# A change to a kernel

A Trainium2 kernel in raw Bass. Each change is traced through the code before it is run; then its result is given, and at the end why.

## The inputs

The reference program's inputs, by name, type and shape:

~~~text
x: float32 [3125, 128]
src: int32 [103125]
dst: int32 [103125]
edge_attr_32: float32 [103125, 32]
L0_gnn_Wq: float32 [256, 128]
L0_gnn_bq: float32 [256]
L0_gnn_Wk: float32 [256, 128]
L0_gnn_bk: float32 [256]
L0_gnn_Wv: float32 [256, 128]
L0_gnn_bv: float32 [256]
L0_gnn_We: float32 [256, 32]
L0_gnn_Wskip: float32 [128, 128]
L0_gnn_bskip: float32 [128]
L0_gnn_ln1_g: float32 [128]
L0_gnn_ln1_b: float32 [128]
L0_gnn_W1: float32 [256, 128]
L0_gnn_b1: float32 [256]
L0_gnn_W2: float32 [128, 256]
L0_gnn_b2: float32 [128]
L0_gnn_ln2_g: float32 [128]
L0_gnn_ln2_b: float32 [128]
L1_gnn_W0: float32 [128, 256]
L1_gnn_as0: float32 [4, 64]
L1_gnn_ad0: float32 [4, 64]
L1_gnn_b0: float32 [256]
L1_gnn_W1: float32 [256, 256]
L1_gnn_as1: float32 [4, 64]
L1_gnn_ad1: float32 [4, 64]
L1_gnn_b1: float32 [256]
L1_gnn_W2: float32 [256, 128]
L1_gnn_as2: float32 [4, 32]
L1_gnn_ad2: float32 [4, 32]
L1_gnn_b2: float32 [128]
L2_gnn_base_w_src: float32 [128, 128]
L2_gnn_spline_w_src: float32 [128, 128, 11]
L2_gnn_base_w_dst: float32 [128, 128]
L2_gnn_spline_w_dst: float32 [128, 128, 11]
L2_gnn_double_attn: float32 [1, 4, 32]
L2_gnn_bias: float32 [128]
L2_gnn_prelu_a: float32 []
L3_gnn_Wq: float32 [4, 128, 32]
L3_gnn_Wk: float32 [4, 128, 32]
L3_gnn_Wv: float32 [4, 128, 32]
~~~

## The kernel

This version passes the check below. Parts that the changes do not touch are left out, as marked.

~~~python
from contextlib import ExitStack
import numpy as np
import concourse.bass as bass
from concourse import mybir
F32 = mybir.dt.float32
I32 = mybir.dt.int32
BF16 = mybir.dt.bfloat16
ALU = mybir.AluOpType
ACT = mybir.ActivationFunctionType
X = mybir.AxisListType.X
P = 128
N = 3125
E = 103125
EROWS = -(-E // P)
NB = -(-N // P)
NP_ = NB * P
NO_NODE = 8191
G = 5
NG = NB // G
NEG = -1e30
LOW = -1e38
NEG_SLOPE = 0.2
GE = 2 * P
CT = 24
GC = CT // 2
NGR = (E + NB * (GE - 1)) // GE
SIZES = [GC] * 34 + [7, 6, 6]
NCH = len(SIZES)
BASE = [sum(SIZES[:k]) for k in range(NCH + 1)]
SHORT = [k for k in range(NCH) if SIZES[k] < GC]
FULL = SHORT[0]
RG = 6
RB = 2
QK = 4
# ... lines 35 to 49 left out
    def sb(self, name, shape, dt=F32, stack=None):
        return (stack or self.keep).enter_context(self.nc.sbuf_tensor(name, shape, dt))
    def dram(self, name, shape, dt=F32):
        return self.nc.dram_tensor(name, shape, dt, kind="Internal").ap()
class Phase:
# ... lines 55 to 64 left out
    def sb(self, name, shape, dt=F32):
        return self.stack.enter_context(self.nc.sbuf_tensor(f"{self.name}_{name}", shape, dt))
    def ps(self, name, shape, dt=F32):
        return self.stack.enter_context(self.nc.psum_tensor(f"{self.name}_{name}", shape, dt))
# ... lines 69 to 76 left out
class Chain:
    def __init__(self, eng, sem, steps=None):
        self.eng, self.sem, self.steps, self.k, self.base, self.first = eng, sem, steps, 0, 0, steps is None
        self.fixed = steps is not None
    def begin(self, i):
        if self.fixed:
            assert self.k in (0, self.steps), self.k
            self.base = i * self.steps
        elif isinstance(i, int):
            self.base, self.first = 0, True
        else:
            if self.first:
                self.steps = self.k
            self.base, self.first = i * self.steps, False
        self.k = 0
    def link(self, ins):
        self.k += 1
        ins.then_inc(self.sem, 1)
        self.eng.wait_ge(self.sem, self.base + self.k)
def loop(eng, n, body):
    body(0)
    if n > 1:
        with eng.Fori(1, n) as i:
            body(i)
def reuse(eng, sem, i, per_step=1):
    if not (isinstance(i, int) and i == 0):
        eng.wait_ge(sem, i * per_step)
def behind(eng, sem, value):
    if not (isinstance(value, int) and value <= 0):
        eng.wait_ge(sem, value)
def bcast(ap, shape, axis):
    return ap.unsqueeze(axis).to_broadcast(shape)
def prepare(c, T, x_in, heads_in, dst_rows, pairs, W, table):
    nc = c.nc
    ph = Phase(c, "prep")
# ... lines 112 to 121 left out
    before = ph.sb("before", [NB, 1])
# ... lines 123 to 127 left out
    begin = ph.sb("begin", [NB, 1])
# ... lines 129 to 148 left out
    srcf = ph.sb("srcf", [P, QK, GE])
    rel_b = ph.sb("rel_b", [P, QK, GE], BF16)
    newf = ph.sb("newf", [P, QK, GE + 1])
    penf = ph.sb("penf", [P, QK, GE + 1])
# ... lines 153 to 159 stand in the diff
    d_meta = c.dram("d_meta", [QN, 6])
    def cols(tab, half):
        return tab.rearrange("p (q u) -> p q u", u=2)[:, :, half]
    with nc.Block() as block:
        @block.gpsimd
        def _(g):
            g.iota(i_col[:], [[P, 1]], base=0, channel_multiplier=1).then_inc(s("iotas"), 1)
            g.iota(i_blk[:], [[P, 1]], base=0, channel_multiplier=P).then_inc(s("iotas"), 1)
            g.iota(i_row[:], [[1, P]], base=0, channel_multiplier=0).then_inc(s("iotas"), 1)
            g.iota(i_grp[:], [[P, QK]], base=0, channel_multiplier=1).then_inc(s("iotas"), 1)
# ... lines 170 to 175 left out
            g.indirect_dma_start(out=row_i[:], out_offset=None, in_=dst_rows[:, :],
                                 in_offset=bass.IndirectOffsetOnAxis(ap=tile_i[:], axis=0)
# ... lines 178 to 184 left out
        def _(sp):
# ... lines 186 to 194 left out
            rows = d_pen.rearrange("(k q u) e -> u q k e", k=QK, u=2)
            for u in range(2):
                sp.dma_start(rows[u], penf[:, :, u * P:u * P + P + 1]).then_inc(s("pen_out"), 16)
# ... lines 198 to 201 left out
            for h in range(4):
                sp.dma_start(T.pen[h * ROW:h * ROW + CT, 0:FULL, :],
                             d_pen[0:FULL * CT, :].rearrange("(c t) e -> t c e", t=CT)).then_inc(s("pen_in"), 16)
                for k in SHORT:
                    sp.dma_start(T.pen[h * ROW:h * ROW + 2 * SIZES[k], k, :],
                                 d_pen[2 * BASE[k]:2 * BASE[k + 1], :]).then_inc(s("pen_in"), 16)
            sp.wait_ge(s("meta_out"), 16)
            sp.dma_start(meta_row[:], d_meta.rearrange("q o -> (q o)").unsqueeze(0)).then_inc(s("meta_in"), 16)
            sp.wait_ge(s("pen_in"), 64 * (1 + len(SHORT)))
# ... lines 211 to 214 left out
        def _(pe):
# ... lines 216 to 225 left out
                        pe.wait_ge(s("cols"), 2 * n + u - 2)
                    for k in range(QK):
                        last = pe.transpose(pt[:, bank, k * P:(k + 1) * P], of[:, k, u * P:(u + 1) * P], T.ident[:])
                    last.then_inc(s("cols_ps"), 1)
# ... lines 230 to 236 stand in the diff
        def _(v):
            ch = Chain(v, s("dve"))
            ch.begin(0)
            v.memset(T.xs[:, NB - 1, :], 0.0).then_inc(s("x_pad"), 1)
            v.memset(T.ones[:], 1.0)
            v.memset(T.one[:], 1.0)
            v.memset(one25[:], 1.0)
            v.memset(T.pent[:], LOW)
            v.wait_ge(s("iotas"), 4)
            v.tensor_copy(j128[:], i_blk[:])
            v.tensor_copy(T.iota[:], i_row[:])
# ... lines 248 to 262 left out
            v.tensor_copy(beginB[:], begin[:].to_broadcast([NB, P])).then_inc(s("beginB"), 1)
# ... lines 264 to 286 left out
            v.nop(nofuse=True).then_inc(s("meta"), 1)
# ... lines 288 to 293 left out
            v.tensor_tensor(relf[:], dstf[:, :, 1:GE + 1], bcast(blk128[:], [P, QK, GE], 2), ALU.subtract
# ... lines 295 to 299 left out
            v.tensor_scalar(penf[:], newf[:], LOW, None, ALU.mult).then_inc(s("penf"), 1)
            v.tensor_scalar(later, newf[:, :, 0:GE], 0.0, NEG, ALU.is_equal, ALU.mult).then_inc(s("later"), 1)
            v.wait_ge(s("penf"), 1)
            for u in range(2):
                v.tensor_reduce(meta[:, :, 2 + u], penf[:, :, u * P:u * P + P], X, ALU.min).then_inc(s("meta"), 1)
                v.tensor_reduce(meta[:, :, 4 + u], penf[:, :, u * P + 1:u * P + P + 1], X, ALU.min
                                ).then_inc(s("meta"), 1)
            for n, tab in enumerate((T.rel, T.src, T.flag)):
                for u in range(2):
                    v.wait_ge(s("cols_ps"), 2 * n + u + 1)
                    v.tensor_copy(cols(tab[:], u), pt[:, 5 + (2 * n + u) % 3, :]).then_inc(s("cols"), 1)
# ... lines 311 to 322 stand in the diff
                v.tensor_copy(T.pent[:, 0:FULL, d, at:CT + at].rearrange("p c (g u) -> p c g u", u=2), whole)
                for k in SHORT:
                    n = 2 * SIZES[k]
# ... lines 326 to 332 stand in the diff
        @block.scalar
        def _(a):
            for i in range(NG):
# ... lines 336 to 338 left out
def message_pass(c, T, name, kind, H, C, W, F, table, nd, acc, attr=None, att=None, ring=None, own_to=None):
    nc = c.nc
    ph = Phase(c, name)
    s = ph.sem
    gat, conv, dot, gatv2 = [kind == k for k in ("gat", "conv", "dot", "gatv2")]
    HT = H * ROW
    kept = ring
    ring = ph.sb("ring", [P, RING, CT, W]) if kept is None else kept.rearrange("p (r t) w -> p r t w", r=RING)
# ... lines 347 to 351 left out
    EXB, SCB = {"gat": (2, 4), "conv": (2, 3), "dot": (3, 3), "gatv2": (3, 3)}[kind]
    ixb = ph.sb("ixb", [P, RING, CT], I32)
    lg = ph.sb("lg", [P, RING if conv else 1, HT])
    shrink = ph.sb("shrink", [P, H])
    ex_ps = ph.ps("ex_ps", [P, 4 if conv else EXB, 512])
    sc_ps = ph.ps("sc_ps", [P, SCB, 512])
    mx_ps = ph.ps("mx_ps", [P, 512])
    if not conv:
        off = ph.sb("off", [P, 2, 2, P], BF16)
    if gatv2:
        z = ph.sb("z", [P, 2, 2, F])
        raw = ph.sb("raw", [P, H * CT])
        inval = ph.sb("inval", [P, CT])
# ... lines 365 to 371 stand in the diff
        fwd, bwd, whole = [ph.sb(n, [HT, P]) for n in ("fwd", "bwd", "whole")]
        runs = ph.sb("runs", [1, 2, HT + 1])
        into = ph.sb("into", [HT, 2])
# ... lines 375 to 378 left out
        row_of = lambda d: mx_ps[0:1, ROWS + d * HT:ROWS + (d + 1) * HT]
    by_head = lambda ap: ap.rearrange("p (h t) -> p h t", h=H)
    tiles_of = lambda ap: by_head(ap)[:, :, 0:CT]
    if gat:
        ex_sum = ph.sb("ex_sum", [P, CT, 8])
        sums = ph.sb("sums", [P, HT])
# ... lines 385 to 400 left out
    with nc.Block() as block:
        @block.gpsimd
        def _(gp):
            for ch in range(NCH):
                r = ch % RING
                gp.wait_ge(s("ix"), ch + 1)
                for g in range(SIZES[ch]):
                    if ch >= RING:
                        gp.wait_ge(s("scat"), BASE[ch - RING] + g + 1)
                    gp.nop(nofuse=True)
                    for u in range(2):
                        t = 2 * g + u
                        width = P if conv else W
                        gp.indirect_dma_start(out=ring[:, r, t, 0:width], out_offset=None, in_=table[:, :],
                                              in_offset=bass.IndirectOffsetOnAxis(ap=ixb[:, r, t:t + 1], axis=0)
                                              ).then_inc(s(f"got{r * GC + g}"), 16)
        @block.sync
        def _(sp):
            def landed(ch):
                for g in range(SIZES[ch]):
                    sp.wait_ge(s(f"got{ch % RING * GC + g}"), 32 * (ch // RING) + 32)
                sp.nop(nofuse=True).then_inc(s("chunk_in"), 1)
# ... lines 423 to 427 left out
            def attributes(ch, r, g):
                n = BASE[ch] + g
                first = sp.value_load(T.e0[0:1, bass.ds(n, 1)], min_val=0, max_val=E)
                if ch >= RING:
                    sp.wait_ge(s("scat"), BASE[ch - RING] + g + 1)
                sp.dma_start(ring[:, r, 2 * g:2 * g + 2, P:P + 32],
                             attr[bass.ds(first, GE), :].rearrange("(u p) f -> p u f", p=P)
                             ).then_inc(s(f"attr_in{r * GC + g}"), 16)
            def own_rows(i, to):
                sp.dma_start(to[:, i * G:(i + 1) * G, :], rows_of(table, i)).then_inc(s("own_in"), 16)
# ... lines 438 to 450 left out
            if kept is not None:
                for i in range(NG):
                    sp.wait_ge(s("scat"), BASE[NCH - RING + ((i + 1) * G - 1) // CT + 1])
# ... lines 454 to 463 left out
        def _(v):
# ... lines 465 to 471 left out
            def logits(i, r, g, use, at):
                n = BASE[i] + g
                if conv and at == 0:
                    v.wait_ge(s(f"got{r * GC + g}"), 32 * use + 32)
                    v.wait_ge(s(f"attr_in{r * GC + g}"), 16 * use + 16)
# ... lines 477 to 485 left out
                if dot:
                    val = prod[:, n % 2]
                    if at == 0:
                        v.wait_ge(s(f"got{r * GC + g}"), 32 * use + 32)
# ... lines 490 to 495 left out
                    if at == 1:
# ... lines 497 to 499 left out
                        v.tensor_reduce(tiles_of(raw).rearrange("p h t -> p t h")[:, 2 * g:2 * g + 2, :],
                                        val.rearrange("p u (h c) -> p u h c", h=H), X, ALU.add).then_inc(s("logits"), 1)
                if gatv2:
                    val = z[:, n % 2].rearrange("p u (h c) -> p u h c", h=H)
                    if at == 0:
                        v.wait_ge(s(f"got{r * GC + g}"), 32 * use + 32)
# ... lines 506 to 522 left out
            def messages(i, r, g):
# ... lines 524 to 527 left out
                rows = ring[:, r, 2 * g:2 * g + 2, :]
                if gatv2:
                    rows = rows.rearrange("p u (h c) -> p u h c", h=H)
                    val = rows[:, :, :, 0:C]
                    v.tensor_tensor(val, val, rows[:, :, :, C:].to_broadcast([P, 2, H, C]), ALU.mult
                                    ).then_inc(s("msg"), 1)
                    return
                val = rows[:, :, W - F:].rearrange("p u (h c) -> p u h c", h=H)[:, :, :, 0:C + 1]
                w = tiles_of(p_sb[:, r, :]).rearrange("p h t -> p t h")[:, 2 * g:2 * g + 2, :]
                v.tensor_tensor(val, val, bcast(w, [P, 2, H, C + 1], 3), ALU.mult).then_inc(s("msg"), 1)
            def add(i, g):
                m = BASE[i] + g
                block_of = v.value_load(T.blk[0:1, bass.ds(m, 1)], min_val=0, max_val=NB - 1)
                v.wait_ge(s("scat"), m + 1)
                v.nop(nofuse=True)
                v.wait_ge(s("added"), m + SCB)
                here = acc[:, bass.ds(block_of, 1), :].rearrange("p o f -> p (o f)")
# ... lines 545 to 557 stand in the diff
            def node_maxima(ch, r, at):
                base = leaky[:] if gat else lg[:, r if conv else 0, :]
                v_T = mx_ps[0:HT, V_T:V_T + P]
                ct = 2 * SIZES[ch]
                if at == -1:
                    mc.begin(ch)
                    if ct < CT:
                        for of in [leaky[:], own[:]] if gat else []:
                            v.memset(by_head(of)[:, :, ct:CT], LOW)
                        v.memset(by_head(lg[:, r if conv else 0, :])[:, :, ct:CT], LOW).then_inc(s("short"), 1)
                        v.wait_ge(s("short"), ch - FULL + 1)
                    if gat:
                        v.wait_ge(s("chunk_in"), ch + 1)
                        v.wait_ge(s("ex"), BASE[ch + 1])
                        v.nop(nofuse=True)
                        halves = [(0, 2, 12)] if ct == CT else [(b, 1, min(12, ct - 12 * b)) for b in range(-(-ct // 12))]
                        for b, n, k in halves:
                            last = v.tensor_reduce(ex_sum[:, 12 * b:12 * b + n * k, :].rearrange("p (b t) k -> p b t k", b=n),
                                                   ex_ps[:, b:b + n, 0:24 * k].rearrange("p b (t k j) -> p b t k j", k=8, j=3),
                                                   X, ALU.add)
# ... lines 578 to 587 left out
                    if dot:
                        v.wait_ge(s("logits"), BASE[ch + 1])
# ... lines 590 to 592 left out
                if at == 1:
# ... lines 594 to 596 left out
                    v.tensor_tensor_scan(fwd[:], pen[:, 0:P], v_T, LOW, ALU.add, ALU.max).then_inc(s("ends"), 1)
# ... lines 598 to 614 left out
                if at == 7:
# ... lines 616 to 618 left out
                    if gat:
                        v.tensor_tensor(low_own[:], own[:], maxima, ALU.subtract).then_inc(s("low"), 1)
                    v.tensor_tensor(low[:], base, maxima, ALU.subtract).then_inc(s("low"), 1)
# ... lines 622 to 630 left out
            def all_maximum(ch, at):
                if at == -1:
                    mc.begin(ch)
                    ct = 2 * SIZES[ch]
                    mc.link(v.tensor_scalar(inval[:, 0:ct], T.rel[:, bass.ds(2 * BASE[ch], ct)], P - 0.5, NEG,
                                            ALU.is_gt, ALU.mult))
                    v.wait_ge(s("logits"), BASE[ch + 1])
                    behind(v, s("p"), ch)
                    v.nop(nofuse=True)
                    mc.link(v.tensor_tensor(lg[:, 0, 0:H * ct].rearrange("p (t h) -> p t h", h=H),
                                            raw[:, 0:H * ct].rearrange("p (t h) -> p t h", h=H),
                                            bcast(inval[:, 0:ct], [P, ct, H], 2), ALU.add))
                    v.tensor_reduce(top1[:], lg[:, 0, 0:H * ct], X, ALU.max).then_inc(s("by_v"), 1)
                if at == 1:
                    v.wait_ge(s("v_T"), ch + 1)
                    mc.link(v.tensor_reduce(most[:, 2:3], mx_ps[0:1, 0:P], X, ALU.max))
                    mc.link(v.tensor_tensor(most[:, 1:2], most[:, 0:1], most[:, 2:3], ALU.max))
                    mc.link(v.tensor_tensor(delta[:, 1:2], most[:, 0:1], most[:, 1:2], ALU.subtract))
                    mc.link(v.tensor_copy(most[:, 0:1], most[:, 1:2]))
                    v.tensor_scalar(delta[:, 0:1], most[:, 1:2], -1.0, None, ALU.mult).then_inc(s("delta"), 1)
# ... lines 651 to 657 stand in the diff
                summed = SIZES[i - 2] if sums_ else 0
                if conv and sums_:
                    one_hot(i - 2, 0)
                if maxima:
                    part(-1)
                for g in range(GC):
# ... lines 664 to 686 left out
            v.memset(acc, 0.0).then_inc(s("added"), SCB)
            if conv:
                v.memset(ring[:, :, :, W - 1:W], 1.0)
            if gatv2:
                v.memset(most[:], LOW).then_inc(s("blank"), 1)
            else:
                v.memset(runs[:], LOW).then_inc(s("blank"), 1)
# ... lines 694 to 697 left out
            v.wait_ge(s("added"), NGR + SCB)
        @block.tensor
        def _(pe):
            def expand(i, r, g, use):
                n = BASE[i] + g
                block_of = pe.value_load(T.blk[0:1, bass.ds(n, 1)], min_val=0, max_val=NB - 1)
                mine = nd[:, bass.ds(block_of, 1), :].rearrange("p o w -> p (o w)")
# ... lines 705 to 726 left out
            def scatter(i, r, g):
# ... lines 728 to 730 left out
                pe.wait_ge(s("added"), m + 1)
                pe.nop(nofuse=True)
                for u in range(2):
                    rows = msgs[:, m % 2, u, :] if conv else ring[:, r, 2 * g + u, W - F:W]
                    last = pe.matmul(sc_ps[:, m % SCB, 0:F], oh[:, m % 4, u, :], rows, start=(u == 0), stop=(u == 1))
                last.then_inc(s("scat"), 1)
            def node_maxima(ch, r, at):
                if at == 0:
                    if conv:
                        pe.wait_ge(s("logits"), 2 * BASE[ch + 1])
                        if ch >= FULL:
                            pe.wait_ge(s("short"), ch - FULL + 1)
# ... lines 743 to 746 left out
                    pe.transpose(mx_ps[0:HT, V_T:V_T + P], lg[:, r if conv else 0, :], T.ident[:]).then_inc(s("v_T"), 1)
# ... lines 748 to 758 left out
                if at == 6:
                    pe.wait_ge(s("whole"), ch + 1)
                    pe.nop(nofuse=True)
                    pe.transpose(mx_ps[:, WHOLE:WHOLE + HT], whole[:], T.ident[0:HT, 0:HT]).then_inc(s("whole_T"), 1)
# ... lines 763 to 767 left out
            def all_maximum(ch, at):
                if at == 0:
                    pe.wait_ge(s("by_v"), ch + 1)
                    pe.nop(nofuse=True)
                    pe.transpose(mx_ps[0:1, 0:P], top1[:], T.ident[:]).then_inc(s("v_T"), 1)
                if at == 2:
                    pe.wait_ge(s("delta"), ch + 1)
                    pe.nop(nofuse=True)
                    pe.matmul(mx_ps[:, P:P + 2], T.ones[:], delta[:], start=True, stop=True).then_inc(s("delta_all"), 1)
# ... lines 777 to 795 left out
        def _(a):
# ... lines 797 to 808 left out
            def one_hots(i, g, reads, sums_):
# ... lines 810 to 820 left out
                if sums_ and not conv:
# ... lines 822 to 824 left out
                    a.activation(oh[:, m % 4], off[:, m % 2], ACT.Relu, bias=T.one[:], scale=-1.0).then_inc(s("oh"), 1)
# ... lines 826 to 837 left out
            def indices(ch, r):
                a.copy(ixb[:, r, 0:2 * SIZES[ch]], T.src[:, bass.ds(2 * BASE[ch], 2 * SIZES[ch])]).then_inc(s("ix"), 1)
            def tile_passes(ch):
                a.copy(pen[:], T.pen[0:HT, bass.ds(ch, 1), :].rearrange("p o e -> p (o e)")).then_inc(s("passes"), 1)
                a.copy(passes[:].rearrange("p d (h t) -> p d h t", h=H),
                       T.pent[:, bass.ds(ch, 1), :, :].rearrange("p o d t -> p (o d) t").unsqueeze(2)
                       .to_broadcast([1, 2, H, ROW])).then_inc(s("passes"), 1)
            def weights(ch, r):
                ct = 2 * SIZES[ch]
                if gat:
                    a.wait_ge(s("low"), 2 * ch + 1)
                    a.nop(nofuse=True)
                    q_at = ring[:, r, 0:ct, :].rearrange("p t (h c) -> p h t c", h=H)[:, :, :, C + 1]
                    a.activation(q_at, tiles_in(low_own[:], ct), ACT.Exp).then_inc(s("p"), 1)
                    a.wait_ge(s("low"), 2 * ch + 2)
                else:
                    a.wait_ge(s("low"), ch + 1)
                a.nop(nofuse=True)
# ... lines 856 to 863 stand in the diff
                    indices(ch + RING, r)
                if not gatv2:
                    tile_passes(ch + 1)
            def shrinks(ch):
                a.wait_ge(s("shrink_log"), ch + 1)
                a.nop(nofuse=True)
                a.activation(shrink[:], shrink_log[:], ACT.Exp).then_inc(s("shrink"), 1)
            def step(i, r, use, reads, maxima, sums_, before):
                read = SIZES[i] if reads else 0
                summed = SIZES[i - 2] if sums_ else 0
                for g in range(GC):
# ... lines 875 to 888 left out
class Dense:
    def __init__(self, c, T, name, acc=None, ph=None, pt=None):
        self.c, self.T, self.nc = c, T, c.nc
        self.ph = ph or Phase(c, name)
        self.s, self.sb = self.ph.sem, self.ph.sb
        self.pt = self.ph.ps("pt", [P, 8, 512]) if pt is None else pt
# ... lines 895 to 898 left out
        self.acc = acc
    def group(self, ap, i):
        return ap[:, bass.ds(i * G, G)]
    def hT_slot(self, j):
        return self.pt[:, 5 + j // 4, (j % 4) * P:(j % 4) * P + P]
    def norm_vector(self, v, ch, i, src, out, tag, relu=False, gain=None, shift=None):
# ... lines 905 to 908 left out
        v.nop(nofuse=True)
# ... lines 910 to 927 left out
    def norm_scalar(self, a, i, tag):
        a.wait_ge(self.s(f"{tag}_var"), i + 1)
        a.activation(self.small[:, 2, :], self.small[:, 1, :], ACT.Sqrt).then_inc(self.s(f"{tag}_std"), 1)
def rows_of(table, i, n=G):
    return table[bass.ds(i * (G * P), n * P), :].rearrange("(b p) w -> p b w", p=P)
class NodeIn:
    def __init__(self, c, T, ph, pt, W, table):
        self.d = Dense(c, T, "in", ph=ph, pt=pt)
        self.T, self.W, self.s, self.pt, self.table = T, W, ph.sem, pt, table
        sb = ph.sb
# ... lines 938 to 943 left out
    def vector(self, v, ch, i):
# ... lines 945 to 947 left out
        d.norm_vector(v, ch, i, d.group(self.T.xs, i), self.h[:], "ln").then_inc(s("h"), 1)
# ... lines 949 to 954 left out
        s, pt = self.s, self.pt
# ... lines 956 to 972 left out
    def scalar(self, a, i):
        s, d, pt = self.s, self.d, self.pt
        d.norm_scalar(a, i, "ln")
        a.wait_ge(s("h"), i + 1)
        a.dma_start(rows_of(self.table, i), self.h[:]).then_inc(s("h_out"), 16)
        a.wait_ge(s("hT_ps"), i + 1)
        a.copy(self.T.hs[:, i * G:(i + 1) * G, :], pt[:, 0:G, 0:P]).then_inc(s("hT"), 1)
        a.wait_ge(s("td_ps"), i + 1)
        a.copy(self.T.nd322[:, i * G:(i + 1) * G, :], pt[:, 0:G, 0:322]).then_inc(s("td"), 1)
def project_weights(v, s, w, HC, a_src, a_dst, prod, heads=4):
# ... lines 983 to 987 left out
    for side in range(2):
        v.tensor_reduce(w[:, :, HC + side * heads:HC + (side + 1) * heads],
                        prod[:, side].rearrange("p m (h c) -> p m h c", h=heads), X, ALU.add).then_inc(s("w_full"), 1)
# ... lines 991 to 1009 left out
def node_after_conv(c, T, W, acc, table):
    H, C, HC = 2, 160, 256
    ph = Phase(c, "conv_out")
    s, sb = ph.sem, ph.sb
    pt = ph.ps("pt", [P, 8, 512])
    acc = acc.rearrange("p b (h c) -> p b h c", h=H)
# ... lines 1016 to 1023 left out
    den, rden = sb("den", [P, G, H]), sb("rden", [P, G, H])
# ... lines 1025 to 1033 left out
    rows = sb("rows", [P, G, 4, 66])
# ... lines 1035 to 1039 left out
    with c.nc.Block() as block:
        @block.gpsimd
        def _(gp):
            gp.wait_ge(s("weights_in"), 16 * n_loads)
            for i in range(NG):
# ... lines 1045 to 1048 left out
                gp.tensor_tensor(h1b[:], h1[:], bcast(vecs["b2"][:], [P, G, P], 1), ALU.add).then_inc(s("h1b"), 1)
        @block.sync
        def _(sp):
# ... lines 1052 to 1056 left out
            for i in range(NG):
                sp.wait_ge(s("rows"), i + 1)
                sp.dma_start(rows_of(table, i), rows[:].rearrange("p g h c -> p g (h c)")).then_inc(s("rows_out"), 16)
            sp.wait_ge(s("rows_out"), 16 * NG)
        @block.vector
        def _(v):
            ch = Chain(v, s("dve"))
            ch.begin(0)
            def attention(i):
                mine = acc[:, blocks(i)]
# ... lines 1067 to 1070 left out
                v.tensor_tensor(att[:, :, 0:66].rearrange("p g (h c) -> p g h c", h=H), mine[:, :, :, P:],
                                bcast(rden[:], [P, G, H, 33], 3), ALU.mult).then_inc(s("agg"), 1)
# ... lines 1073 to 1098 left out
            def last_norms(i):
# ... lines 1100 to 1111 left out
                v.nop(nofuse=True).then_inc(s("x1"), 1)
# ... lines 1113 to 1118 left out
            v.memset(att[:, :, 66], 1.0).then_inc(s("one"), 1)
            v.wait_ge(s("one"), 1)
# ... lines 1121 to 1204 left out
        def _(a):
# ... lines 1206 to 1208 left out
            def take_sums(i):
# ... lines 1210 to 1212 left out
                a.copy(attT[:], pt[0:67, 0:G, 2 * P:3 * P]).then_inc(s("aggT"), 1)
# ... lines 1214 to 1219 left out
            def take_up(i):
                a.wait_ge(s("up_ps"), i + 1)
                for m in range(2):
                    a.activation(up[:, m, 0:4, :], pt[:, m, :].rearrange("p (g n) -> p g n", g=4), ACT.Identity,
                                 bias=w["b1"][:, m:m + 1])
                    last = a.activation(up[:, m, 4, :], pt[:, 2, m * P:(m + 1) * P], ACT.Identity, bias=w["b1"][:, m:m + 1])
                last.then_inc(s("up"), 1)
            def take_rows(i):
# ... lines 1228 to 1231 left out
                a.copy(rows[:, :, :, 0:64], pt[:, 3:8, 0:HC].rearrange("p g (h c) -> p g h c", h=4)).then_inc(s("rows"), 1)
            a.wait_ge(s("one"), 1)
            for k in range(NG + 1):
                if k < NG:
                    take_sums(k)
                if k:
# ... lines 1238 to 1242 left out
                    a.copy(hT[:, 4, :], pt[:, 6, P:2 * P]).then_inc(s("hT"), 1)
                if k < NG:
# ... lines 1245 to 1247 left out
                    a.copy(h1T[:, 4, :], pt[:, 1, 0:P]).then_inc(s("h1T"), 1)
# ... lines 1249 to 1253 left out
def with_self_loop(v, ch, i, acc, own, loop_part, total, rden, H, C):
    grp = acc[:, i * G:(i + 1) * G]
    mine = own[:, i * G:(i + 1) * G, :].rearrange("p g (h c) -> p g h c", h=H)
# ... lines 1257 to 1261 left out
def node_between_gats(c, T, W, name, bias_n, w_n, as_n, ad_n, HC, acc, ring, table):
    H, C = 4, 64
    CO = HC // H
    ph = Phase(c, name)
    s, sb = ph.sem, ph.sb
    pt = ph.ps("pt", [P, 8, 512])
    acc = acc.rearrange("p b (h c) -> p b h c", h=H)
    w = sb("w", [P, 2, HC + 8])
    bias = sb("bias", [P, 2])
    vec_of = {"a_src": as_n, "a_dst": ad_n}
    vecs = {k: sb(k, [P, W[n].shape[-1]]) for k, n in vec_of.items()}
    rden = sb("rden", [P, G, H])
# ... lines 1274 to 1279 left out
    rows = back[:, n_hT:n_hT + n_rows].rearrange("p (b g h c) -> p b g h c", b=2, g=G, h=H)
# ... lines 1281 to 1283 left out
    with c.nc.Block() as block:
        @block.sync
        def _(sp):
# ... lines 1287 to 1289 left out
            sp.dma_start(bias[:], W[bias_n]).then_inc(s("bias_in"), 16)
            for i in range(NG):
                sp.wait_ge(s("rows"), i + 1)
# ... lines 1293 to 1297 left out
        def _(gp):
            for i in range(NG):
                mine = own[:, blocks(i), :].rearrange("p g (h c) -> p g h c", h=H)
# ... lines 1301 to 1305 left out
        def _(v):
            ch = Chain(v, s("dve"))
            ch.begin(0)
            def divided(i):
                here = total[:, i % 2]
# ... lines 1311 to 1315 left out
                v.tensor_tensor(o[:, i % 2].rearrange("p g (h c) -> p g h c", h=H), here[:, :, :, 0:C],
                                bcast(rden[:], [P, G, H, C], 3), ALU.mult).then_inc(s("o"), 1)
            for m in range(2):
                last = v.memset(rows[:, m, :, :, CO], 1.0)
            last.then_inc(s("one"), 1)
# ... lines 1321 to 1351 left out
        def _(a):
            def take_turned(i):
                a.wait_ge(s("hT_ps"), i + 1)
                behind(a, s("xp_ps"), i - 1)
                for m in range(2):
                    a.activation(hT[:, i % 2, m, 0:4, :], pt[:, 5 + m, :].rearrange("p (g n) -> p g n", g=4), ACT.Relu,
                                 bias=bias[:, m:m + 1])
                    last = a.activation(hT[:, i % 2, m, 4, :], pt[:, 7, m * P:(m + 1) * P], ACT.Relu, bias=bias[:, m:m + 1])
                last.then_inc(s("hT"), 1)
            def take_rows(i):
                a.wait_ge(s("xp_ps"), i + 1)
                reuse(a, s(f"rows_out{i % 2}"), i // 2, 16)
                a.copy(ab[:, blocks(i), :], pt[:, 0:G, HC:HC + 8]).then_inc(s("ab"), 1)
                a.copy(rows[:, i % 2, :, :, CO + 1], pt[:, 0:G, HC:HC + 4])
                a.copy(rows[:, i % 2, :, :, 0:CO], pt[:, 0:G, 0:HC].rearrange("p g (h c) -> p g h c", h=H)
                       ).then_inc(s("rows"), 1)
            a.wait_ge(s("one"), 1)
# ... lines 1369 to 1376 left out
def linear_in_weights(v, s, w, w_att, att_of, level, att, slope):
    v.tensor_scalar(att[:], att_of[:], 1.0 - slope, None, ALU.mult)
    v.tensor_scalar(level[:], att_of[:], slope, None, ALU.mult).then_inc(s("level"), 1)
    v.wait_ge(s("level"), 1)
    for f in range(1 + BASES):
# ... lines 1382 to 1386 left out
        v.tensor_reduce(w[:, f, :, :, 32], w_att[:], X, ALU.add).then_inc(s("w_full"), 1)
def node_kan(c, T, W, acc, own, table, att):
    H, C = 4, 32
    HC = H * (C + 1)
    ph = Phase(c, "kan")
    s, sb = ph.sem, ph.sb
    pt = ph.ps("pt", [P, 8, 512])
    acc = acc.rearrange("p b (h c) -> p b h c", h=H)
    w = sb("w", [P, 1 + BASES, 2, H, C + 1])
    w_att = sb("w_att", [P, 2, H, C])
    att_of, level = sb("att_of", [P, P]), sb("level", [P, P])
# ... lines 1398 to 1402 left out
    rden = sb("rden", [P, G, H])
# ... lines 1404 to 1412 left out
    rows = sb("rows", [P, G, HC])
    blocks = lambda i: slice(i * G, (i + 1) * G)
    with c.nc.Block() as block:
        @block.sync
        def _(sp):
# ... lines 1418 to 1420 left out
            for i in range(NG):
                sp.wait_ge(s("both"), i + 1)
                sp.dma_start(rows_of(table, i), rows[:]).then_inc(s("both_out"), 16)
            sp.wait_ge(s("both_out"), 16 * NG)
        @block.gpsimd
        def _(gp):
            def self_loops(i):
                mine = own[:, blocks(i), :].rearrange("p g (h c) -> p g h c", h=H)
# ... lines 1429 to 1432 left out
                gp.tensor_tensor(xb[:], T.xs[:, blocks(i), :], bcast(b2[:], [P, G, P], 1), ALU.add).then_inc(s("xb"), 1)
# ... lines 1434 to 1534 left out
        def _(a):
# ... lines 1536 to 1546 left out
            def features(i):
# ... lines 1548 to 1550 left out
                a.copy(hT[:, 512:], pt[:, 6, 0:P]).then_inc(s("hT"), 1)
                a.wait_ge(s("hT"), i + 1)
                a.activation(ex[:], hT[:], ACT.Exp, scale=-1.0).then_inc(s("ex"), 1)
# ... lines 1554 to 1556 left out
            def squares(n):
# ... lines 1558 to 1560 left out
                a.nop(nofuse=True).then_inc(s("near2"), 1)
# ... lines 1562 to 1564 left out
            def results(i):
# ... lines 1566 to 1568 left out
                a.copy(rows[:], pt[:, 0:G, 0:HC]).then_inc(s("both"), 1)
# ... lines 1570 to 1585 left out
def node_after_kan(c, T, W, acc, table):
    H, C = 4, 32
    d = Dense(c, T, "kan_out", acc)
    s, pt = d.s, d.pt
# ... lines 1590 to 1628 stand in the diff
                ch.link(v.tensor_scalar(o2[:], o3[:], 0.0, None, ALU.max))
                ch.link(v.tensor_tensor(o3[:], o[:], o2[:], ALU.add))
                ch.link(v.tensor_tensor(x3[:], d.group(T.xs, i), o3[:], ALU.add))
# ... lines 1632 to 1642 stand in the diff
                    last = pe.transpose(pt[:, j, 3 * P:4 * P], h[:, j, :], T.ident[:])
                last.then_inc(s("hT_ps"), 1)
                pe.wait_ge(s("hT"), i + 1)
# ... lines 1646 to 1665 stand in the diff
    ph = Phase(c, "out")
    s = ph.sem
    den = ph.sb("den", [P, NB, H])
    rden = ph.sb("rden", [P, NB, H])
    o = ph.sb("o", [P, NB, P])
    res = ph.sb("res", [P, NB, P])
    acc = acc.rearrange("p b (h c) -> p b h c", h=H)
    with c.nc.Block() as block:
        @block.vector
        def _(v):
            ch = Chain(v, s("dve"))
            ch.begin(0)
            ch.link(v.tensor_scalar(den[:], acc[:, :, :, C], 1e-9, None, ALU.max))
            ch.link(v.reciprocal(rden[:], den[:]))
            ch.link(v.tensor_tensor(o[:].rearrange("p b (h c) -> p b h c", h=H), acc[:, :, :, 0:C],
                                    bcast(rden[:], [P, NB, H, C], 3), ALU.mult))
# ... lines 1682 to 1692 left out
def build(nc, A, out):
    c = Ctx(nc)
    T = Tables()
    T.ident = c.sb("ident", [P, P])
    T.ones = c.sb("ones", [1, P])
    T.iota = c.sb("iota", [P, P])
    T.turn = c.sb("turn", [4 * ROW, 4 * ROW])
    T.pid = c.sb("pid", [P, 1])
    T.one = c.sb("one", [P, 1])
    T.xs = c.sb("xs", [P, NB, P])
    T.hs = c.sb("hs", [P, NB, P])
    T.src = c.sb("src", [P, 2 * QN], I32)
    T.rel = c.sb("rel", [P, 2 * QN])
    T.flag = c.sb("flag", [P, 2 * QN])
# ... lines 1707 to 1712 stand in the diff
    T.d_rel = c.dram("d_rel", [QN, GE], BF16)
    tab = {w: c.dram(f"tab{w}", [NP_, w]) for w in (128, 264, 136, 132, 260)}
    sums = ExitStack()
    acc = c.sb("acc322", [P, NB, 322], stack=sums)
    nodes = ExitStack()
    T.nd322 = c.sb("nd322", [P, NB, 322], stack=nodes)
    prepare(c, T, A["x"], A["heads"], A["dst_rows"], A["pairs"], A, tab[128])
    message_pass(c, T, "conv", "conv", 2, 160, 161, 322, tab[128], T.nd322[:], acc[:], attr=A["attr"])
    nodes.close()
    node_after_conv(c, T, A, acc[:], tab[264])
    sums.close()
    acc = c.sb("acc264", [P, NB * 272])
    att = c.sb("att", [P, P])
    sums_of = lambda f: acc[:, 0:NB * f].rearrange("p (b f) -> p b f", f=f)
    for n, after in (("gat0", ("mid0", "L1_b0", "L1_W1", "L1_as1", "L1_ad1", 256)),
                     ("gat1", ("mid1", "L1_b1", "L1_W2", "L1_as2", "L1_ad2", 128))):
        with ExitStack() as kept:
            ring = c.sb(f"{n}_ring", [P, RING * CT, 264], stack=kept)
# ... lines 1731 to 1734 left out
    T.nd = c.sb("nd", [P, NB, 132])
# ... lines 1736 to 1794 left out
~~~

## The check

Each version is built for the chip and then run in the instruction-level simulator with its race detector on. The run must end, and the outputs must be finite and agree with the reference within bounds. A version can fail by a data race, a semaphore race, a deadlock, NaN or inf, wrong values, a read of memory that it has not written, or a refusal by the build. The simulator fills memory that was never written with NaN and refuses most reads of bytes that still belong to an earlier tile.

## Change 1, to the kernel above

~~~diff
--- before.py
+++ after.py
@@ -153,7 +153,7 @@
     later = dstf[:, :, 0:GE]
     meta = ph.sb("meta", [P, QK, 6])
     meta_row = ph.sb("meta_row", [1, QN, 6])
-    firsts = ph.sb("firsts", [1, NCH])
+    firsts = ph.sb("firsts", [1, 2, NCH])
     pt = ph.ps("pt", [P, 8, 512])
     node_in = NodeIn(c, T, ph, pt, W, table)
     d_pen = c.dram("d_pen", [2 * QN, P + 1])
@@ -230,7 +230,9 @@
             node_in.tensor(pe, 1)
             pe.wait_ge(s("firsts"), 1)
             pe.wait_ge(s("cols"), 6)
-            pe.matmul(pt[:, 5, 0:NCH], T.ones[:], firsts[:], start=True, stop=True).then_inc(s("firsts_ps"), 1)
+            pe.matmul(pt[:, 5, 0:NCH], T.ones[:], firsts[:, 0, :], start=True, stop=True).then_inc(s("firsts_ps"), 1)
+            pe.wait_ge(s("firsts"), 2)
+            pe.matmul(pt[:, 6, 0:NCH], T.ones[:], firsts[:, 1, :], start=True, stop=True).then_inc(s("firsts_ps"), 1)
             for i in range(2, NG):
                 node_in.tensor(pe, i)
         @block.vector
@@ -311,12 +313,16 @@
             node_in.vector(v, in_ch, 1)
             v.wait_ge(s("cols"), 6)
             for k in SHORT:
-                v.tensor_copy(firsts[:, k:k + 1], T.rel[0:1, 2 * BASE[k]:2 * BASE[k] + 1])
-            v.tensor_copy(firsts[:, 0:FULL], T.rel[0:1, 0:FULL * CT].rearrange("p (c t) -> p c t", t=CT)[:, :, 0]
+                v.tensor_copy(firsts[:, 0, k:k + 1], T.rel[0:1, 2 * BASE[k]:2 * BASE[k] + 1])
+            v.tensor_copy(firsts[:, 0, 0:FULL], T.rel[0:1, 0:FULL * CT].rearrange("p (c t) -> p c t", t=CT)[:, :, 0]
                           ).then_inc(s("firsts"), 1)
             v.wait_ge(s("meta_in"), 16)
             v.tensor_copy(T.blk[:], meta_row[:, :, 0])
             v.tensor_copy(T.e0[:], meta_row[:, :, 1])
+            for k in SHORT:
+                v.tensor_copy(firsts[:, 1, k:k + 1], meta_row[:, BASE[k]:BASE[k] + 1, 0])
+            v.tensor_copy(firsts[:, 1, 0:FULL], meta_row[:, 0:BASE[FULL], 0].rearrange("p (c g) -> p c g", g=GC)[:, :, 0]
+                          ).then_inc(s("firsts"), 1)
             for d in range(2):
                 at = 1 - d
                 whole = meta_row[:, 0:BASE[FULL], 2 + 2 * d:4 + 2 * d].rearrange("p (c g) o -> p c g o", g=GC)
@@ -326,7 +332,8 @@
                     v.tensor_copy(T.pent[:, k, d, at:n + at].rearrange("p (g u) -> p g u", u=2),
                                   meta_row[:, BASE[k]:BASE[k + 1], 2 + 2 * d:4 + 2 * d])
                     v.memset(T.pent[:, k, d, n + at:CT + at], 0.0)
-            v.wait_ge(s("firsts_ps"), 1)
+            v.wait_ge(s("firsts_ps"), 2)
+            v.tensor_copy(T.first[:], pt[:, 6, 0:NCH])
             v.tensor_scalar(T.chosen[:], pt[:, 5, 0:NCH], T.pid[:], None, ALU.is_equal).then_inc(s("chosen"), 1)
             for i in range(2, NG):
                 node_in.vector(v, in_ch, i)
@@ -365,7 +372,6 @@
         top1 = ph.sb("top1", [P, 1])
         most = ph.sb("most", [1, 4])
         delta = ph.sb("delta", [1, 2])
-        both = ph.sb("both", [P, 2])
     else:
         low = ph.sb("low", [P, HT])
         shrink_log = ph.sb("shrink_log", [P, H])
@@ -545,13 +551,13 @@
                 v.tensor_tensor(here, here, sc_ps[:, m % SCB, 0:F], ALU.add).then_inc(s("added"), 1)
             def shrink_sums(ch):
                 v.wait_ge(s("shrink"), ch + 1)
+                block_of = v.value_load(T.blk[0:1, bass.ds(BASE[ch], 1)], min_val=0, max_val=NB - 1)
+                v.nop(nofuse=True)
+                v.wait_ge(s("added"), BASE[ch] + SCB)
                 if gatv2:
-                    v.wait_ge(s("added"), BASE[ch] + SCB)
-                    v.tensor_scalar(acc, acc, shrink[:, 0:1], None, ALU.mult).then_inc(s("shrunk"), 1)
+                    here = acc[:, bass.ds(block_of, 1), :].rearrange("p o f -> p (o f)")
+                    v.tensor_scalar(here, here, shrink[:, 0:1], None, ALU.mult).then_inc(s("shrunk"), 1)
                 else:
-                    block_of = v.value_load(T.blk[0:1, bass.ds(BASE[ch], 1)], min_val=0, max_val=NB - 1)
-                    v.nop(nofuse=True)
-                    v.wait_ge(s("added"), BASE[ch] + SCB)
                     here = acc[:, bass.ds(block_of, 1), :].rearrange("p o (h c) -> p (o h) c", h=H)
                     v.tensor_tensor(here, here, bcast(shrink[:], [P, H, F // H], 2), ALU.mult).then_inc(s("shrunk"), 1)
                 v.wait_ge(s("shrunk"), ch + 1)
@@ -651,7 +657,7 @@
                 if at == 3:
                     v.wait_ge(s("delta_all"), ch + 1)
                     v.nop(nofuse=True)
-                    v.tensor_copy(both[:], mx_ps[:, P:P + 2]).then_inc(s("low"), 1)
+                    v.tensor_copy(T.level[:, ch, :], mx_ps[:, P:P + 2]).then_inc(s("low"), 1)
             def step(i, r, use, reads, maxima, sums_, before):
                 part = lambda at: all_maximum(i - 1, at) if gatv2 else node_maxima(i - 1, (r - 1) % RING, at)
                 read = SIZES[i] if reads else 0
@@ -856,8 +862,8 @@
                 if gatv2:
                     a.activation(ring[:, r, 0:ct, :].rearrange("p t (h c) -> p t h c", h=H)[:, :, :, C],
                                  lg[:, 0, 0:H * ct].rearrange("p (t h) -> p t h", h=H), ACT.Exp,
-                                 bias=both[:, 0:1]).then_inc(s("p"), 1)
-                    a.activation(shrink[:, 0:1], both[:, 1:2], ACT.Exp).then_inc(s("shrink"), 1)
+                                 bias=T.level[:, ch, 0:1]).then_inc(s("p"), 1)
+                    a.activation(shrink[:, 0:1], T.level[:, ch, 1:2], ACT.Exp).then_inc(s("shrink"), 1)
                 else:
                     a.activation(p_sb[:, r, :], low[:], ACT.Exp).then_inc(s("p"), 1)
                 if ch + RING < NCH:
@@ -1590,39 +1596,56 @@
     w = d.sb("w", [P, 3 * P])
     bias = d.sb("bias", [P, P])
     slope = d.sb("slope", [P, 1])
-    den = d.sb("den", [P, G, H])
-    rden = d.sb("rden", [P, G, H])
+    reached = d.sb("reached", [P, NB, NCH])
+    levels = d.sb("levels", [P, NB, NCH])
+    level = d.sb("level", [P, NB])
+    rise = d.sb("rise", [P, NB])
+    part = d.sb("part", [P, NB])
+    den = d.sb("den", [P, NB, H])
+    rden = d.sb("rden", [P, NB, H])
+    ratio = d.sb("ratio", [P, NB, H])
+    sums = acc.rearrange("p b (h c) -> p b h c", h=H)
     o = d.sb("o", [P, G, P])
     o2 = d.sb("o2", [P, G, P])
     o3 = d.sb("o3", [P, G, P])
     x3 = d.sb("x3", [P, G, P])
     h = d.sb("h", [P, G, P])
     hT = d.sb("hT", [P, G, P])
-    rows = d.sb("rows", [P, G, P + H * (C + 1)])
-    val = rows[:, :, P:].rearrange("p g (h c) -> p g h c", h=H)
+    rows = d.sb("rows", [P, 2, G, P + H * (C + 1)])
+    val = rows[:, :, :, P:].rearrange("p b g (h c) -> p b g h c", h=H)
     with c.nc.Block() as block:
         @block.sync
         def _(sp):
             sp.dma_start(w[:], W["L3_w"]).then_inc(s("weights_in"), 16)
             sp.dma_start(bias[:], W["L2_bias"].partition_broadcast(P)).then_inc(s("weights_in"), 16)
             sp.dma_start(slope[:], W["L2_prelu_a"].partition_broadcast(P)).then_inc(s("weights_in"), 16)
-            def body(i):
+            for i in range(NG):
                 sp.wait_ge(s("qvk"), i + 1)
-                sp.dma_start(rows_of(table, i), rows[:]).then_inc(s("qvk_out"), 16)
-            loop(sp, NG, body)
-            sp.wait_ge(s("qvk_out"), 16 * NG)
+                sp.dma_start(rows_of(table, i), rows[:, i % 2]).then_inc(s(f"qvk_out{i % 2}"), 16)
+            for b in range(2):
+                sp.wait_ge(s(f"qvk_out{b}"), 16 * len(range(b, NG, 2)))
         @block.vector
         def _(v):
             ch = Chain(v, s("dve"))
-            v.memset(val[:, :, :, C], 1.0).then_inc(s("one"), 1)
+            ch.begin(0)
+            for b in range(2):
+                v.memset(val[:, b, :, :, C], 1.0).then_inc(s("one"), 1)
+            ch.link(v.tensor_tensor(reached[:], bcast(T.first[:], [P, NB, NCH], 1),
+                                    bcast(T.iota[:, 0:NB], [P, NB, NCH], 2), ALU.is_gt))
+            ch.link(v.scalar_tensor_tensor(levels[:], reached[:], -LOW, bcast(T.level[:, :, 0], [P, NB, NCH], 1),
+                                           ALU.mult, ALU.add))
+            ch.link(v.tensor_reduce(level[:], levels[:], X, ALU.min))
+            v.tensor_scalar(rise[:], level[:], -1.0, T.level[:, NCH - 1, 0:1], ALU.mult, ALU.add).then_inc(s("rise"), 1)
+            v.wait_ge(s("part"), 1)
+            ch.link(v.tensor_tensor(den[:], sums[:, :, :, C], bcast(part[:], [P, NB, H], 2), ALU.mult))
+            ch.link(v.tensor_scalar(den[:], den[:], 1e-16, None, ALU.add))
+            ch.link(v.reciprocal(rden[:], den[:]))
+            ch.link(v.tensor_tensor(ratio[:], rden[:], bcast(part[:], [P, NB, H], 2), ALU.mult))
             v.wait_ge(s("weights_in"), 48)
-            def body(i):
-                ch.begin(i)
-                acc = d.group(d.acc, i).rearrange("p g (h c) -> p g h c", h=H)
-                ch.link(v.tensor_scalar(den[:], acc[:, :, :, C], 1e-16, None, ALU.add))
-                ch.link(v.reciprocal(rden[:], den[:]))
-                ch.link(v.tensor_tensor(o[:].rearrange("p g (h c) -> p g h c", h=H), acc[:, :, :, 0:C],
-                                        bcast(rden[:], [P, G, H, C], 3), ALU.mult))
+            for i in range(NG):
+                mine = sums[:, i * G:(i + 1) * G]
+                ch.link(v.tensor_tensor(o[:].rearrange("p g (h c) -> p g h c", h=H), mine[:, :, :, 0:C],
+                                        bcast(ratio[:, i * G:(i + 1) * G], [P, G, H, C], 3), ALU.mult))
                 ch.link(v.tensor_tensor(o2[:], o[:], d.group(T.hs, i), ALU.add))
                 ch.link(v.tensor_tensor(o3[:], o2[:], bcast(bias[:], [P, G, P], 1), ALU.add))
                 v.tensor_scalar(o[:], o3[:], 0.0, slope[:], ALU.min, ALU.mult)
@@ -1632,11 +1655,10 @@
                 v.tensor_scalar(d.group(T.xs, i), x3[:], 1.0, None, ALU.mult)
                 reuse(v, s("hT_ps"), i)
                 d.norm_vector(v, ch, i, x3[:], h[:], "ln").then_inc(s("h"), 1)
-            loop(v, NG, body)
         @block.tensor
         def _(pe):
             pe.wait_ge(s("weights_in"), 48)
-            def body(i):
+            for i in range(NG):
                 pe.wait_ge(s("h"), i + 1)
                 reuse(pe, s("qvk"), i)
                 for j in range(G):
@@ -1646,20 +1668,22 @@
                 for j in range(G):
                     last = pe.matmul(pt[:, j, 0:3 * P], hT[:, j, :], w[:], start=True, stop=True)
                 last.then_inc(s("qvk_ps"), 1)
-            loop(pe, NG, body)
         @block.scalar
         def _(a):
-            a.wait_ge(s("one"), 1)
-            def body(i):
-                d.norm_scalar(a, i, "ln")
+            a.wait_ge(s("one"), 2)
+            a.wait_ge(s("rise"), 1)
+            a.activation(part[:], rise[:], ACT.Exp).then_inc(s("part"), 1)
+            d.norm_scalar(a, 0, "ln")
+            for i in range(NG):
                 a.wait_ge(s("hT_ps"), i + 1)
                 a.copy(hT[:], pt[:, 0:G, 3 * P:4 * P]).then_inc(s("hT"), 1)
+                if i + 1 < NG:
+                    d.norm_scalar(a, i + 1, "ln")
                 a.wait_ge(s("qvk_ps"), i + 1)
-                reuse(a, s("qvk_out"), i, 16)
+                behind(a, s(f"qvk_out{i % 2}"), 16 * (i // 2))
                 a.copy(d.group(T.nd, i)[:, :, 0:P], pt[:, 0:G, 2 * P:3 * P])
-                a.copy(val[:, :, :, 0:C], pt[:, 0:G, P:2 * P].rearrange("p g (h c) -> p g h c", h=H))
-                a.copy(rows[:, :, 0:P], pt[:, 0:G, 0:P]).then_inc(s("qvk"), 1)
-            loop(a, NG, body)
+                a.copy(val[:, i % 2, :, :, 0:C], pt[:, 0:G, P:2 * P].rearrange("p g (h c) -> p g h c", h=H))
+                a.copy(rows[:, i % 2, :, 0:P], pt[:, 0:G, 0:P]).then_inc(s("qvk"), 1)
     d.ph.close()
 def node_out(c, T, acc, out):
     H, C = 4, 32
@@ -1707,6 +1731,8 @@
     T.blk = c.sb("blk", [1, QN], I32)
     T.e0 = c.sb("e0", [1, QN], I32)
     T.chosen = c.sb("chosen", [P, NCH])
+    T.first = c.sb("first", [P, NCH])
+    T.level = c.sb("level", [P, NCH, 2])
     T.pen = c.sb("pen", [4 * ROW, NCH + 1, P + 1])
     T.pent = c.sb("pent", [1, NCH + 1, 2, ROW])
     T.nd24 = c.sb("nd24", [P, NB, 24], BF16)
~~~

### Trace

1. The diff in order.
 - `firsts` becomes [1, 2, NCH].
 - PE gets a second matmul into `pt` bank 6, on `firsts`=2.
 - Vector fills row 1 of `firsts` from `meta_row` field 0, waits `firsts_ps` 2 and copies bank 6 to `T.first`.
 - `both` is dropped.
 - `shrink_sums` for gatv2 scales one block of `acc`.
 - `T.level[:, ch, :]` replaces `both` as copy target and as activation bias.
 - `node_after_kan` gains `reached`, `levels`, `level`, `rise`, `part`, `ratio`, full-size `den`/`rden`, two-slot `rows`, semaphores `rise`, `part`, `qvk_out0/1`, unrolled loops, and an earlier `norm_scalar`.
 - `T.first` [P, 37] and `T.level` [P, 37, 2] are allocated.

2. Shapes in prepare. NGR = (103125 + 25·255)//256 = 109500//256 = 427, and 34·12+7+6+6 = 427, so NCH = 37, FULL = 34 and BASE[34] = 408. `meta_row[:, 0:408, 0]` as (c g) with g=12 gives [1, 34, 12], and column 0 gives [1, 34], matching `firsts[:, 1, 0:34]`. The SHORT copies take groups 408, 415 and 421 into columns 34 to 36. All 37 elements of row 1 are written before the second increment, which sits on the last copy of the same in-order vector queue. Every operand is on partition 0.

3. Does PE hang on `firsts` 2? PE now stops before `node_in.tensor(pe, 2)`. Vector reaches the second increment after `meta_in` 16, which comes from sync's load behind `meta_out`. Vector already had to pass `meta_in` before `node_in.vector(v, in_ch, 2)`, and `firsts_ps` comes after it. The printed part of sync's path to that load names `pen_out` and `meta_out`, both fed by vector's earlier results. No cycle appears.

4. Is bank 6 free when the new matmul writes it? The `cols` copies use banks 5 + (2n+u)%3, so bank 6 is read for indices 1 and 4; `pe.wait_ge(s("cols"), 6)` covers both. NodeIn's printed PSUM reads are `pt[:, 0:G, ...]`, banks 0 to 4; its tensor body is left out. Vector reads bank 6 only after `firsts_ps` 2. The Trainium skill's PSUM page asks for separation by bank and quadrant: PE writes and the vector read of bank 6 are separated by that wait. The later vector increments of node_in step 2 come after the read in vector order. `T.first` is fp32, and its values are block numbers 0 to 24, small integers multiplied by one.

5. `T.level` in the message pass. For ch = 0, 17 and 36, vector copies `mx_ps[:, P:P+2]` to a distinct pair of columns and raises `low` to ch+1. ACT's `weights` waits `low` ch+1 in the non-gat branch, then reads columns 0 and 1 of that chunk. A fresh slot per chunk removes the old overwrite hazard of `both`. `ch` is a Python integer, since `SIZES[ch]` is indexed with it. All 37 slots are written, over 128 partitions. Two fp32 per chunk is exactly what `T.level` holds.

6. `shrink_sums`. The load of `T.blk`, the nop and the wait `added` ≥ BASE[ch]+SCB now serve both branches. The initial memset gives SCB and each add gives 1, so all adds of earlier chunks have landed. `here` is [P, 132] with pointer scalar `shrink[:, 0:1]`; the wait `shrunk` ch+1 still follows. In chunk 0, delta is about -1e38, shrink is 0, and `acc` is 0, so the product stays 0. Order is closed.

7. Is scaling only the first block right? Block numbers rise with group index. A block that starts inside chunk c is summed at level c; if it continues into c+1 it is that chunk's first block, and it is scaled by exp(most_c − most_{c+1}). A block spanning three chunks is scaled at each of the later starts. So a block ends at the level of the last chunk whose first block is ≤ b. What numbers the padding groups carry is in left-out lines; the load's bounds limit them to NB−1.

8. Recovering that level. `reached` is 1 where first[ch] > b; `levels` = reached·1e38 + (−most_ch). −most falls or stays with ch, so the min over ch with first ≤ b is the last such chunk's. `rise` = −level + level[36] = most_b − most_final ≤ 0, hence part = exp(rise) is in [0, 1]. den = sum·part + 1e-16 and ratio = part/den, so o = num·part/(sum·part + 1e-16), the same quantity as a global rescale. If part underflows, den is 1e-16, its reciprocal is 1e16, and ratio is 0: finite.
 Broadcasts: `T.first` on axis 1 and `T.iota[:, 0:25]` on axis 2 both give [P, 25, 37]; `T.iota` holds the column index, from `i_row`. 1e38 lies below the fp32 maximum.

9. Could the vector chain use stale values? reached→levels→level is linked. The Trainium skill's VectorE page says the drain does not make a same-engine read after write safe; the links supply waits. `rise` follows the link of `level`; ACT waits `rise` 1 and writes `part`; vector waits `part` 1. den→den→rden→ratio are all linked, and the in-place den add covers identical elements. `ch.begin(0)` sets base 0 and is called once, so the k-th link waits for k across all five trips; the removed per-trip `begin` has no remaining use here.

10. Early `norm_scalar`: deadlock? Trip 0: ACT does norm 0, waits `hT_ps` 1, copies hT, then norm 1 waits `ln_var` 2. Vector trip 1 needs `hT_ps` 1, already given, and no `qvk`. PE meanwhile needs only `hT` 1 for its matmuls. Trip 3 has the same pattern with 4 and 5; trip 4 skips the norm. The sqrt result of trip i is consumed by vector before its `h` and before the next variance, so `small` is not overwritten early. PE's transposes of trip i+1 wait `qvk` i+1, so PSUM banks 0 to 4 are not rewritten under ACT's reads.

11. Two-slot `rows`. Both memsets raise `one` to 2, and ACT waits 2 before everything. `behind` values: i=0,1 → 0, skipped; 2,3 → 16; 4 → 32 on slot 0. Slot 0 carries trips 0, 2, 4, final wait 48; slot 1 carries 1, 3, final wait 32. One DMA per semaphore is in flight, since trip i+2's `qvk` follows trip i's completion. Column C is written by the memsets only, 0:C by ACT. The DMA source is [P, 5, 260], matching `table` rows.

12. Space. Phase growth is two 3700-byte tables, about 5200 bytes more `rows` and small vectors, roughly 14 KiB, after the large ring phases; the persistent growth is 444 bytes. A full total cannot be formed from the printed code.

13. Weighing. The riskiest new access is the per-block `acc` scaling with its deferred correction; the monotone levels and the `reached` mask close the values, and the `added`/`shrunk` waits close the order. The bank 6 matmul is closed by `cols` 6 and `firsts_ps` 2. No fault follows from the printed lines; the forecast is a pass, with residual doubt over left-out lines and space.

Verdict before the run: it passes the check (chance of passing: 86 in 100).

### Result

The version passed the check. It also gave the right result on a Trainium2 chip.

## Why change 1 passed

A near version failed with a semaphore race:

~~~text
SemaphoreRace: Activation (I-177328) waits for semaphore $196 kan_out_qvk_out >= 16, which can be met by SP (I-177012) (incremented it to 16) and also by SP (I-177014) (incremented it to 32): on hardware the wait may pass after either.
~~~

From that version to this one:

~~~diff
--- before.py
+++ after.py
@@ -1622,6 +1622,7 @@
             for i in range(NG):
                 sp.wait_ge(s("qvk"), i + 1)
-                sp.dma_start(rows_of(table, i), rows[:, i % 2]).then_inc(s("qvk_out"), 16)
-            sp.wait_ge(s("qvk_out"), 16 * NG)
+                sp.dma_start(rows_of(table, i), rows[:, i % 2]).then_inc(s(f"qvk_out{i % 2}"), 16)
+            for b in range(2):
+                sp.wait_ge(s(f"qvk_out{b}"), 16 * len(range(b, NG, 2)))
         @block.vector
         def _(v):
@@ -1680,5 +1681,5 @@
                     d.norm_scalar(a, i + 1, "ln")
                 a.wait_ge(s("qvk_ps"), i + 1)
-                reuse(a, s("qvk_out"), max(i - 1, 0), 16)
+                behind(a, s(f"qvk_out{i % 2}"), 16 * (i // 2))
                 a.copy(d.group(T.nd, i)[:, :, 0:P], pt[:, 0:G, 2 * P:3 * P])
                 a.copy(val[:, i % 2, :, :, 0:C], pt[:, 0:G, P:2 * P].rearrange("p g (h c) -> p g h c", h=H))
~~~

The place where this could most easily have broken is the two-slot `rows` buffer in `node_after_kan`. ACT refills slot 0 in trip 2 and must know that the DMA of trip 0 has read it.

In the near version both slots counted on one `qvk_out`. In trip 2 ACT waited for `max(2 - 1, 0)` times 16 = 16. Trip 1 has no wait, so its `qvk` lets sync issue the second DMA while the first may still be in flight. The message names this: the wait for `kan_out_qvk_out >= 16` can be met by I-177012 (to 16) or I-177014 (to 32).

The rule comes from the message and from the Trainium skill's DMA page: completion is not FIFO per issuing engine, and two DMAs in flight on one semaphore can fill its count early, so a wait for one of them alone needs that slot's own semaphore.

Here `s(f"qvk_out{i % 2}")` gives each slot its own count, and `behind(a, s(f"qvk_out{i % 2}"), 16 * (i // 2))` waits for 16, 16 and 32 in trips 2, 3 and 4. The next DMA on a slot needs the `qvk` that ACT raises only after that wait, so one increment can meet it. The old kernel's `reuse(a, s("qvk_out"), i, 16)` kept a single DMA in flight.

The trace in hindsight. Step 11 decided it: wait values 0, 0, 16, 16, 32 and final waits 48 and 32 recount correctly, as does "One DMA per semaphore is in flight".

Three places rest on left-out lines: step 3 on what feeds `meta_out`, step 4 on NodeIn's tensor body (the printed `hT_slot` reaches banks 5 and 6, but no printed line calls it), and step 10 on when `norm_vector` consumes the square root. The pass settles these for the simulator, along with the padding numbers of step 7 and the space of step 12. The chip's right result is reported separately. Step 13 ranks the `acc` scaling as the riskiest access; the near run points to `rows`.

To carry over. When a single staging buffer becomes two alternating slots, check that each slot's DMA has its own semaphore where the other slot's may be in flight with it, and that the next increment on it cannot be issued until the slot's wait has passed or the increments which that wait counts have landed.
